# A change to a kernel

A Trainium2 kernel in raw Bass. Each change is traced through the code before it is run; then its result is given, and at the end why.

## The kernel

This version passes the check below. Parts that the changes do not touch are left out, as marked.

~~~python
from contextlib import ExitStack
import concourse.bass as bass
from concourse import mybir
F32 = mybir.dt.float32
BF16 = mybir.dt.bfloat16
F32R = mybir.dt.float32r
I32 = mybir.dt.int32
ACT = mybir.ActivationFunctionType
ALU = mybir.AluOpType
AX = mybir.AxisListType
P = 128
S = 2048
NT = S // P
BANK = 512
NC = S // BANK
NH = 16
HD = P // NH
NPIECE = 3
HIGH = -4096
PROD = 4 * HD
# ... lines 21 to 27 stand in the diff
NPROBS = 3
VW = HD + 1
PART = S * NH // P
NE, FF = 8, 256
LH, LD = 8, 64
INNER = LH * LD
NPAIR = LH // 2
WINDOW = 64
KEYS = P + WINDOW
HID = int(P * 4 * 2 / 3)
LN_EPS = 1e-5
NEG = -1e30
def chunk(c):
    return slice(c * BANK, (c + 1) * BANK)
def bank(psum, n, wide=1):
    return psum[:, n * BANK:(n + wide) * BANK]
def load_inputs(nc, psum, x, x_T, ident, loads):
    with ExitStack() as ctx:
        x_tok = ctx.enter_context(nc.sbuf_tensor("x_tok", [P, NT, P], F32))
        turned = [bank(psum, c) for c in range(NC)]
        x_in = ctx.enter_context(nc.semaphore("x_in"))
        loaded = ctx.enter_context(nc.semaphore("loaded"))
        turned_full = ctx.enter_context(nc.semaphore("turned_full"))
        x_done = ctx.enter_context(nc.semaphore("x_done"))
        block = ctx.enter_context(nc.Block())
        here, there = loads[0::2], loads[1::2]
        @block.sync
        def _(sp):
            sp.dma_start(x_tok[:, :, :], x[0].rearrange("(t p) f -> p t f", p=P)).then_inc(x_in, 16)
            sp.dma_start(ident[0], ident[1]).then_inc(x_in, 16)
            for to, source in here:
                sp.dma_start(to, source).then_inc(loaded, 16)
            sp.wait_ge(loaded, 16 * len(loads))
        @block.scalar
        def _(act):
            for to, source in there:
                act.dma_start(to, source).then_inc(loaded, 16)
        @block.tensor
        def _(pe):
            pe.wait_ge(x_in, 32)
            for t in range(NT):
                m = nc.tensor.transpose(turned[t // 4][:, t % 4 * P:(t % 4 + 1) * P], x_tok[:, t, :], ident[0])
                if t % 4 == 3:
                    m.then_inc(turned_full, 1)
        @block.vector
        def _(dve):
            for c in range(NC):
                dve.wait_ge(turned_full, c + 1)
                nc.vector.tensor_copy(x_T[:, chunk(c)], turned[c][:, :]).then_inc(x_done, 1)
# ... lines 77 to 83 left out
        block = ctx.enter_context(nc.Block())
        @block.tensor
        def _(pe):
            for t in range(NT):
                m = nc.tensor.transpose(turned[t // 4][:, t % 4 * P:(t % 4 + 1) * P], x_T[:, t * P:(t + 1) * P], ident)
                if t % 4 == 3:
                    m.then_inc(turned_full, 1)
        @block.vector
        def _(dve):
            for c in range(NC):
                dve.wait_ge(turned_full, c + 1)
                nc.vector.tensor_copy(x_tok[:, 4 * c:4 * c + 4, :], turned[c][:, :].rearrange("p (t f) -> p t f", f=P)).then_inc(tok_done, 1)
        @block.sync
        def _(sp):
            for c in range(NC):
                sp.wait_ge(tok_done, c + 1)
                sp.dma_start(out[0, c * BANK:(c + 1) * BANK, :].rearrange("(t p) f -> p t f", p=P),
                             x_tok[:, 4 * c:4 * c + 4, :]).then_inc(stored, 16)
            sp.wait_ge(stored, 16 * NC)
# ... lines 103 to 112 left out
        block = ctx.enter_context(nc.Block())
        @block.scalar
        def _(act):
            for l, (c, _) in enumerate(layers):
                nc.scalar.activation(c_silu[:, l:l + 1], c, ACT.Silu).then_inc(silu_done, 1)
        @block.tensor
        def _(pe):
            for l, (_, wmod) in enumerate(layers):
                pe.wait_ge(silu_done, l + 1)
                for n in range(6):
                    m = nc.tensor.matmul(mod_ps[:, l, n // 3, n % 3:n % 3 + 1], wmod[:, n * P:(n + 1) * P],
                                         c_silu[:, l:l + 1], start=True, stop=True)
            m.then_inc(mod_full, 1)
# ... lines 126 to 139 left out
def norm(nc, psum, name, src_T, out_T, averages, eps, scale, shift=None, add_to=None):
    centred = shift is not None
    centring, mean_rows, first_rows = averages[:, 0:P], averages[:, P:P + 32], averages[:, 2 * P:3 * P]
    with ExitStack() as ctx:
        sb = lambda n, s: ctx.enter_context(nc.sbuf_tensor(f"{name}_{n}", s, F32))
# ... lines 145 to 149 left out
        sem = lambda n: ctx.enter_context(nc.semaphore(f"{name}_{n}"))
# ... lines 151 to 159 left out
        block = ctx.enter_context(nc.Block())
        @block.tensor
        def _(pe):
            if centred:
                for c in range(NC):
                    nc.tensor.matmul(less_mean[c], centring, src_T[:, chunk(c)], start=True, stop=True).then_inc(mean_off, 1)
            pe.wait_ge(square_done, NC)
            for c in range(NC):
                last = nc.tensor.matmul(var[32 * c:32 * c + 32, :], mean_rows, square[:, chunk(c)], start=True, stop=True)
            last.then_inc(var_full, 1)
            pe.wait_ge(inv_done, 1)
            for c in range(NC):
                rows = slice(32 * c, 32 * c + 32)
                nc.tensor.matmul(spread[c], first_rows[rows, :], inv[rows, :], start=True, stop=True).then_inc(spread_full, 1)
        @block.scalar
        def _(act):
            for c in range(NC):
                if centred:
                    act.wait_ge(mean_off, c + 1)
                nc.scalar.activation(square[:, chunk(c)], less_mean[c] if centred else src_T[:, chunk(c)], ACT.Square).then_inc(square_done, 1)
            act.wait_ge(eps_set, 1)
            act.wait_ge(var_full, 1)
            nc.scalar.activation(std[:, :], var, ACT.Sqrt, bias=eps_col[:, :]).then_inc(std_done, 1)
            if centred and add_to is None:
                for c in range(NC):
                    act.wait_ge(scaled_done, c + 1)
                    nc.scalar.activation(out_T[:, chunk(c)], scaled[:, chunk(c)], ACT.Identity, bias=shift)
# ... lines 187 to 204 left out
def project(nc, psum, name, h_T, wq, wk, wv, q_dram, k_dram, v_aug, bias=None, rope=None):
    NB = 3
    with ExitStack() as ctx:
        raw = [[bank(psum, 2 * b + n) for n in range(2)] for b in range(2)]
        v_ps = [bank(psum, 4 + b) for b in range(2)]
        sb = lambda n: ctx.enter_context(nc.sbuf_tensor(f"{name}_{n}", [P, NB, BANK], F32))
        full, turn = sb("full"), sb("turn")
        piece = ctx.enter_context(nc.sbuf_tensor(f"{name}_piece", [P, NB, 2, BANK], F32))
        sem = lambda n: ctx.enter_context(nc.semaphore(f"{name}_{n}"))
# ... lines 214 to 222 left out
        block = ctx.enter_context(nc.Block())
# ... lines 224 to 240 left out
        def _(dve):
# ... lines 242 to 247 left out
            for n, (c, i) in enumerate(work):
                to, ps = full[:, n % NB, :], raw[n % 2]
# ... lines 250 to 265 left out
            for c in range(NC):
                dve.wait_ge(v_full, c + 1)
                to = v_aug[:, 4 * c:4 * c + 4, :, 0:HD]
# ... lines 269 to 275 left out
        def _(pool):
            for n in range(len(work)):
                pool.wait_ge(high_done, n + 1)
                nc.gpsimd.tensor_tensor(piece[:, n % NB, 1, :], full[:, n % NB, :], piece[:, n % NB, 0, :], ALU.subtract).then_inc(low_done, 1)
        @block.sync
        def _(sp):
            for n, (c, i) in enumerate(work):
                sp.wait_ge(low_done, n + 1)
                to = k_dram[:, :, chunk(c)] if i else q_dram[:, c]
                sp.dma_start(to.rearrange("n p s -> p n s"),
                             piece[:, n % NB, :, :]).then_inc(stored[n % NB], 16)
            for b in range(NB):
                sp.wait_ge(stored[b], 16 * len(work[b::NB]))
def divide_by_sums(nc, psum, name, z_T, den, den_rows, x_T, ident, wo=None, gate=None):
    with ExitStack() as ctx:
# ... lines 291 to 294 left out
        sem = lambda n: ctx.enter_context(nc.semaphore(f"{name}_{n}"))
# ... lines 296 to 301 left out
        block = ctx.enter_context(nc.Block())
        @block.tensor
        def _(pe):
            pe.wait_ge(inv_done, 1)
            for part in range(S // PART):
                c, at = divmod(part * PART, BANK)
# ... lines 308 to 314 left out
            else:
                pe.wait_ge(z_done, NC)
# ... lines 317 to 321 left out
                pe.wait_ge(regroup_done, NC)
# ... lines 323 to 327 left out
        def _(dve):
# ... lines 329 to 337 left out
            for c in range(NC):
                dve.wait_ge(out_full, c + 1)
                if wo is not None:
                    nc.vector.scalar_tensor_tensor(x_T[:, chunk(c)], back[c], gate, x_T[:, chunk(c)], ALU.mult, ALU.add)
                else:
                    nc.vector.tensor_tensor(z_T[:, chunk(c)], x_T[:, chunk(c)], front[c], ALU.add)
class Plan:
# ... lines 345 to 353 stand in the diff
        tiles = [[(u, qt, pr, kc, i) for qt in range(4) for pr in range(2) for kc in range(c + 1 if causal else NC) for i in range(2)]
                 for u, (g, c) in enumerate(self.units)]
        self.stream = []
        self.turn_at = []
        self.done_at = []
        for u, mine in enumerate(tiles):
            for n, tile in enumerate(mine):
                if u > 0 and n == BEHIND:
                    self.turn_at.append(len(self.stream))
                    self.stream.append((u - 1,))
                self.stream.append(tile)
            self.done_at.append(len(self.stream))
# ... lines 366 to 371 stand in the diff
    def width(self, qt, c, kc):
        return (qt + 1) * P if self.causal and kc == c else BANK
    def from_column(self, u, kb):
        return max(0, kb - 4 * self.units[u][1]) * P if self.causal else 0
    def on_diagonal(self, u, kb):
        return kb // 4 == self.units[u][1]
def attention(nc, psum, name, causal, scale, q_dram, k_dram, v_aug, z_dram, z_T, den, x_T, ident, mask=None):
    plan = Plan(causal)
    units, steps, stream = plan.units, plan.steps, plan.stream
    NU, NS = len(units), len(steps)
# ... lines 382 to 388 stand in the diff
        neg_max = [sb(f"neg_max{b}", [P, 2, 8]) for b in range(2)]
# ... lines 390 to 410 stand in the diff
        neg_done = sem("neg_done")
        high_done = sem("high_done")
        low_done = sem("low_done")
        st_full = sem("st_full")
        st_free = sem("st_free")
# ... lines 416 to 419 left out
        QIN, KIN, MIN_, ZOUT = 16 * 4, 16 * 4, 16 * 2, 16 * 4
        diagonals = [s for s, (u, kb) in enumerate(steps) if plan.on_diagonal(u, kb)]
        diag_number = {s: n for n, s in enumerate(diagonals)}
        block = ctx.enter_context(nc.Block())
        @block.sync
        def _(sp):
            def set_ones(b):
                for i in range(2):
                    row = 64 * i + PROD
                    sp.dma_start(k_rows[b][row:row + 2, :, :].rearrange("n p s -> n (p s)"), ones[:, :]).then_inc(ones_in[b], 16)
            def zero_max(u):
# ... lines 431 to 442 stand in the diff
                    for a in range(2):
                        rows = slice(64 * i + 16 * a, 64 * i + 16 * a + 16)
                        piece = q_dram[a, c].rearrange("(g i d p) s -> g i d (p s)", g=NG, i=2, p=2)[g, i]
                        sp.dma_start(q_rows[u % NQ][rows, :, :].rearrange("r p s -> r (p s)"),
                                     piece.unsqueeze(0).to_broadcast([2, HD, 2 * BANK])).then_inc(q_in[u % NQ], 16)
            def put_max(u):
                sp.wait_ge(ring_free, plan.turn_at[u] + 1)
                for i in range(2):
                    row, at = 64 * i + PROD, i * 16
                    sp.dma_start(q_rows[u % NQ][row:row + 2, :, :].rearrange("o p (t q) -> o (p t) q", q=P),
                                 max_rows[u % 2][at:at + 16, :]).then_inc(m_in[u % NQ], 16)
# ... lines 454 to 457 left out
                    h = 4 * g + j
                    sp.dma_start(z_dram[h * (HD + 1):(h + 1) * (HD + 1), chunk(c)], z_sb[u % 2][32 * j:32 * j + HD + 1, :]).then_inc(z_out[u % 2], 16)
            load_k(0)
            sp.wait_ge(fill_set, 2)
# ... lines 462 to 486 stand in the diff
            of_heads = z_dram.rearrange("(h r) s -> h r s", r=HD + 1)
            for n in range(4):
                some = slice(n * NH // 4, (n + 1) * NH // 4)
                sp.dma_start(z_T[n * P // 4:(n + 1) * P // 4, :], of_heads[some, 0:HD, :]).then_inc(z_in, 16)
# ... lines 491 to 493 left out
        def _(pool):
            for s, (u, kb) in enumerate(steps):
                if plan.on_diagonal(u, kb):
                    at = kb % 4 * P
                    for pr in range(2):
                        mine = probs[s % NPROBS][:, pr, :, at:at + P]
                        pool.wait_ge(st_free, 2 * s + pr + 1)
# ... lines 501 to 503 left out
                        else:
                            n = diag_number[s]
                            if n >= 2 and pr == 0:
                                pool.wait_ge(pv_done, diagonals[n - 2] + 1)
                            nc.gpsimd.affine_select(diag[n % 2][:, pr, :, :], mine, [[0, 2], [-1, P]], ALU.is_ge, 0.0, base=0,
                                                    channel_multiplier=1).then_inc(diag_done, 1)
        @block.vector
# ... lines 511 to 517 stand in the diff
                nc.vector.memset(one_only[:, HD:HD + 1], 1.0).then_inc(v_set, 1)
            def negate(u):
                dve.wait_ge(ring_free, plan.done_at[u])
                parts = units[u][1] + 1 if causal else NC
                nc.vector.tensor_reduce(neg_max[u % 2][:, :, :].rearrange("p i x -> p (i x)"), part_max[u % 2][:, :, 0:parts],
                                        AX.X, ALU.max, negate=True).then_inc(neg_done, 1)
# ... lines 524 to 530 left out
                                        ALU.subtract).then_inc(low_done, 1)
            for e, (u, *tile) in enumerate(stream):
                dve.wait_ge(ring_full, e + 1)
                if tile:
                    qt, pr, kc, i = tile
# ... lines 536 to 550 stand in the diff
                            negate(before)
                        if e == plan.done_at[before] + 1:
                            high(before)
                        if e == plan.done_at[before] + 2:
# ... lines 555 to 560 left out
        def _(act):
            for u in range(2):
                g, c = units[u]
                for i in range(2):
                    for a in range(2):
                        rows = slice(64 * i + 16 * a, 64 * i + 16 * a + 16)
# ... lines 567 to 571 left out
                for i in range(2):
                    row = 64 * i + PROD
                    act.dma_start(q_rows[u][row:row + 2, :, :].rearrange("n p s -> n (p s)"), zeros[:, :]).then_inc(zeros_in[u], 16)
            def take_z(u):
                act.wait_ge(pv_done, plan.first_step[u + 1])
                if u >= 2:
                    act.wait_ge(z_out[u % 2], ZOUT * (u // 2))
                nc.scalar.activation(z_sb[u % 2][:, :], z_ps[:, :], ACT.Copy).then_inc(z_free, 1)
            for s, (u, kb) in enumerate(steps):
                at = plan.from_column(u, kb)
                if s >= NPROBS:
# ... lines 583 to 629 stand in the diff
                u, kb = steps[s]
# ... lines 631 to 637 stand in the diff
                pe.wait_ge(st_free, 2 * s + 2)
                if plan.on_diagonal(u, kb):
                    pe.wait_ge(diag_done, 2 * diag_number[s] + 2)
                heads = [(j, 4 * units[u][0] + j, probs[s % NPROBS][:, j // 2, j % 2, :]) for j in range(4)]
                rows = lambda j: slice(32 * j, 32 * j + VW)
                middle = BANK if causal else min(BANK, max(0, kb - 4 * units[u][1]) * P)
                if middle < BANK:
                    for j, h, p in heads:
                        m = nc.tensor.matmul(z_ps[rows(j), middle:BANK], one_only[:, :], p[:, middle:BANK], start=first, stop=last,
                                             skip_group_check=True)
                if middle > at:
                    for j, h, p in heads:
                        m = nc.tensor.matmul(z_ps[rows(j), at:middle], v_aug[:, kb, h, :], p[:, at:middle], start=first, stop=last,
                                             skip_group_check=True)
                if not causal and plan.on_diagonal(u, kb):
                    n = diag_number[s] % 2
                    for j, h, p in heads:
# ... lines 655 to 679 stand in the diff
    with ExitStack() as ctx:
        sb = lambda n, d=F32: ctx.enter_context(nc.sbuf_tensor(f"route_{n}", [P, NT, NE], d))
        logits, is_top, order, taken, left = sb("logits"), sb("is_top"), sb("order"), [sb("first"), sb("second")], sb("left")
        share = sb("share")
        col = lambda n: ctx.enter_context(nc.sbuf_tensor(f"route_{n}", [P, NT], F32))
        top, best, gap, odds, total, w1, w2 = [col("top1"), col("top2")], col("best"), col("gap"), col("odds"), col("total"), col("w1"), col("w2")
# ... lines 686 to 688 left out
        logits_full = ctx.enter_context(nc.semaphore("logits_full"))
        rows_clear = ctx.enter_context(nc.semaphore("rows_clear"))
        step = ctx.enter_context(nc.semaphore("route_step"))
        gap_done = ctx.enter_context(nc.semaphore("gap_done"))
        odds_done = ctx.enter_context(nc.semaphore("odds_done"))
        pieces_done = ctx.enter_context(nc.semaphore("pieces_done"))
        rows_full = ctx.enter_context(nc.semaphore("rows_full"))
        wide = lambda a: a[:, :].unsqueeze(2).to_broadcast([P, NT, NE])
        block = ctx.enter_context(nc.Block())
        @block.tensor
        def _(pe):
            for t in range(NT):
                m = nc.tensor.matmul(logit_ps[:, t, :], h_T[:, t * P:(t + 1) * P], gate_w, start=True, stop=True)
            m.then_inc(logits_full, 1)
            pe.wait_ge(pieces_done, 1)
            for t in range(NT):
                m = nc.tensor.transpose(row_ps[t // 8][:, t % 8 * P:(t % 8 + 1) * P],
                                        pieces[:, t, :, :].rearrange("p n e -> p (n e)"), ident)
                if t % 8 == 7:
                    m.then_inc(rows_full, 1)
        @block.scalar
        def _(act):
            act.wait_ge(gap_done, 1)
            nc.scalar.activation(odds[:, :], gap[:, :], ACT.Exp).then_inc(odds_done, 1)
# ... lines 713 to 759 left out
def experts(nc, psum, h_T, w13, w2, w_rows, pick, y_T, x_T, gate):
    with ExitStack() as ctx:
        g_ps, u_ps, w_ps = ([bank(psum, 2 * n + b) for b in range(2)] for n in range(3))
        out_ps = bank(psum, 6)
        sb = lambda n, k: [ctx.enter_context(nc.sbuf_tensor(f"moe_{n}{b}", [P, BANK], F32)) for b in range(k)]
        silu, up, act_w = sb("silu", 2), sb("up", 2), sb("act_w", 4)
        total = sb("total", 1)[0]
        sem = lambda n: ctx.enter_context(nc.semaphore(f"moe_{n}"))
# ... lines 768 to 774 left out
        N = 2 * NE
        block = ctx.enter_context(nc.Block())
        @block.tensor
        def _(pe):
# ... lines 779 to 782 left out
            def body(c, some_before):
                at = bass.ds(c * BANK, BANK)
# ... lines 785 to 805 left out
        def _(act):
            def body(c):
                for n in range(N):
                    act.wait_ge(up_full, c * N + n + 1)
                    nc.scalar.activation(silu[n % 2][:, :], g_ps[n % 2][:, :], ACT.Silu).then_inc(silu_done, 1)
            with act.Fori(0, NC) as c:
                body(c)
# ... lines 813 to 835 left out
        block = ctx.enter_context(nc.Block())
        @block.vector
        def _(dve):
            nc.vector.tensor_copy(out_T[0:P // 2, :], src_T[0:P // 2, :])
        @block.scalar
        def _(act):
            nc.scalar.activation(out_T[P // 2:P, 1:S], src_T[P // 2:P, 0:S - 1], ACT.Copy)
        @block.gpsimd
        def _(pool):
            nc.gpsimd.memset(out_T[P // 2:P, 0:1], 0.0)
# ... lines 846 to 848 left out
def local_project(nc, psum, name, hs_T, w_in, w_v, tables, scales, pair_rows, pair_spread, q_T, k_T, v_tok, q_scale):
    with ExitStack() as ctx:
        sb = lambda n, s: ctx.enter_context(nc.sbuf_tensor(f"{name}_{n}", s, F32))
        sem = lambda n: ctx.enter_context(nc.semaphore(f"{name}_{n}"))
# ... lines 853 to 884 left out
        block = ctx.enter_context(nc.Block())
        items = [(c, n) for c in range(NC) for n in range(N)]
        @block.sync
        def _(sp):
            for c in range(NC):
                for i, w in ((0, 2), (1, 0)):
                    if c > 0:
                        sp.wait_ge(straight_done, (c - 1) * N + (i + 1) * NPAIR)
                    sp.dma_start(table[i][:, :, :], tables[:, w:w + 2, chunk(c)]).then_inc(table_in[i], 16)
# ... lines 894 to 992 left out
        def _(pool):
            for g, (c, n) in enumerate(items):
                m = n % NPAIR
                pool.wait_ge(swapped_done, g + 1)
                pool.wait_ge(straight_done, g + 1)
                if n < NPAIR and c > 0:
                    pool.wait_ge(k_done, (c - 1) * NPAIR + m + 1)
                to = k_turned[:, m, :] if n < NPAIR else q_T[:, 4 * c:4 * c + 4, m, :]
                tiles = lambda a: a if n < NPAIR else a.rearrange("p (t i) -> p t i", t=4)
                nc.gpsimd.tensor_tensor(to, tiles(straight[g % 2][:, :]), tiles(swapped[g % 2][:, :]), ALU.add).then_inc(turned, 1)
            pool.wait_ge(pad_set, 1)
def local_attend(nc, psum, name, q_T, k_T, v_tok, q_scale, w_out, bands, ident, ident_bf, x_T):
    with ExitStack() as ctx:
        sb = lambda n, s, d=F32: ctx.enter_context(nc.sbuf_tensor(f"{name}_{n}", s, d))
        sem = lambda n: ctx.enter_context(nc.semaphore(f"{name}_{n}"))
# ... lines 1008 to 1011 left out
        scale = [sb(f"scale{b}", [P, LH]) for b in range(2)]
# ... lines 1013 to 1016 left out
        probs = [sb(f"probs{b}", [P, LH, KEYS]) for b in range(2)]
# ... lines 1018 to 1040 left out
        block = ctx.enter_context(nc.Block())
# ... lines 1042 to 1073 left out
        def _(pool):
            def step(i, b, now, flip, put):
                if now:
                    t = i + 1
                    for u in range(2):
                        pool.wait_ge(inv_done, t * 2 + u + 1)
                        pool.wait_ge(exp_done, t * 2 + u + 1)
                        mine = probs[1 - b][:, heads_of(u), :]
                        nc.gpsimd.tensor_tensor(mine, mine, inv[1 - b][:, heads_of(u)].unsqueeze(2).to_broadcast([P, 4, KEYS]),
                                                ALU.mult).then_inc(share_done, 1)
            steps(pool, step)
# ... lines 1085 to 1183 left out
        def _(dve):
            def maxima(t, b, u):
                if u == 0:
                    after(dve, exp_done, (t - 1) * 2)
                    nc.vector.tensor_copy(scale[b][:, :].unsqueeze(1), q_scale[:, bass.ds(t, 1), :]).then_inc(scale_in, 1)
                dve.wait_ge(score_full, t * 2 + u + 1)
                for half in range(2):
                    nc.vector.tensor_reduce(neg_max[b][:, 4 * u + half:4 * u + half + 3:2],
                                            score[2 * half + u][:, 0:2 * KEYS].rearrange("p (h k) -> p h k", h=2),
                                            AX.X, ALU.max, negate=True).then_inc(max_done, 1)
                dve.wait_ge(scale_in, t + 1)
                dve.wait_ge(max_done, t * 4 + 2 * u + 2)
                nc.vector.tensor_tensor(bias[b][:, heads_of(u)], neg_max[b][:, heads_of(u)], scale[b][:, heads_of(u)], ALU.mult).then_inc(bias_done, 1)
# ... lines 1197 to 1200 left out
            def step(i, b, now, flip, put):
# ... lines 1202 to 1211 left out
                if put:
                    dve.wait_ge(out_full, i)
                    at = bass.ds((i - 1) * P, P)
                    nc.vector.tensor_tensor(x_T[:, at], x_T[:, at], out_ps[:, 0:P], ALU.add).then_inc(out_done, 1)
            steps(dve, step)
def feed_forward(nc, psum, name, u_T, w1, b1, w2, b2, x_T):
    parts = [min(P, HID - n * P) for n in range(-(-HID // P))]
    NP = len(parts)
    with ExitStack() as ctx:
# ... lines 1221 to 1223 left out
        sem = lambda n: ctx.enter_context(nc.semaphore(f"{name}_{n}"))
# ... lines 1225 to 1230 left out
        block = ctx.enter_context(nc.Block())
# ... lines 1232 to 1251 left out
        def _(act):
            for i, (c, n) in enumerate(work):
                act.wait_ge(up_full, i + 1)
                r = slice(0, parts[n])
                nc.scalar.activation(gelu[i % 2][r, :], g_ps[i % 2][r, :], ACT.Gelu, bias=b1[r, 1, n:n + 1]).then_inc(gelu_done, 1)
        @block.vector
        def _(dve):
            def add(c):
                dve.wait_ge(down_done, (c + 1) * NP)
                nc.vector.scalar_tensor_tensor(x_T[:, chunk(c)], out_ps[c % 2][:, :], b2, x_T[:, chunk(c)], ALU.add, ALU.add).then_inc(out_done, 1)
# ... lines 1262 to 1270 left out
def clear_semaphores(nc, first):
    last = max(nc.released_uncleared_semaphores)
    with nc.Block() as block:
        @block.gpsimd
        def _(pool):
            pool.sem_clear(range(first, last + 1))
def forward(nc, a, out):
    with ExitStack() as ctx:
        sb = lambda n, s, d=F32: ctx.enter_context(nc.sbuf_tensor(n, s, d))
        x_T, h_T, u_T = (sb(n, [P, S])[:, :] for n in ("x_T", "h_T", "u_T"))
        psum = ctx.enter_context(nc.psum_tensor("psum", [P, 8 * BANK], F32))
        q_dram = nc.dram_tensor("q_pieces", [2, NC, P, BANK], F32, kind="Internal").ap()
        k_dram = nc.dram_tensor("k_pieces", [2, P, S], F32, kind="Internal").ap()
        z_dram = nc.dram_tensor("z_heads", [NH * (HD + 1), S], F32, kind="Internal").ap()
        def held(scope, *names):
            return {n: scope.enter_context(nc.sbuf_tensor(f"{n}_sb", list(a[n].shape), a[n].dtype)) for n in names}
        full = lambda t: t[tuple(slice(None) for _ in t.shape)]
        early = held(ctx, "averages", "masks", "cols")
# ... lines 1289 to 1303 stand in the diff
            @block.scalar
            def _(act):
                for n, b in late.items():
                    act.dma_start(full(b), a[n]).then_inc(late_in, 16)
        w0, w1, w2 = early["w_attn0"], early["w_attn1"], early["w_attn2"]
# ... lines 1309 to 1324 left out
        with ExitStack() as rope:
            angle = rope.enter_context(nc.sbuf_tensor("rope_sb", [P, 2, S], F32))
            rope_in = rope.enter_context(nc.semaphore("rope_in"))
            with nc.Block() as block:
                @block.sync
                def _(sp):
                    sp.dma_start(angle[:, :, :], a["rope"]).then_inc(rope_in, 16)
                    sp.wait_ge(rope_in, 16)
# ... lines 1333 to 1338 left out
        with nc.Block() as block:
            @block.sync
            def _(sp):
                sp.wait_ge(late_in, 16 * len(late))
        w_rows = moe.enter_context(nc.sbuf_tensor("w_rows", [P, S], BF16))[:, :]
        router(nc, psum, u_T, full(late["gate_w"]), full(late["rank"]), ident_bf, w_rows)
# ... lines 1345 to 1350 stand in the diff
        divide_by_sums(nc, psum, "com2", z_T, den, den_rows, x_T, ident, w2[:, 3, :], gate_of(1, 0))
# ... lines 1352 to 1367 stand in the diff
                normed = ffn.enter_context(nc.sbuf_tensor(f"ffn{l}_T", [P, S], F32))[:, :]
                norm(nc, psum, f"lnf{l}", u_T, normed, averages, LN_EPS, cols[f"lg{l}"], cols[f"lb{l}"])
                feed_forward(nc, psum, f"ff{l}", normed, late["w_up"][:, l, :], late["b_up"][:, l], late["w_down"][:, l], cols[f"b2{l}"], h_T)
        with ExitStack() as last:
            with nc.Block() as block:
                @block.vector
                def _(dve):
                    nc.vector.scalar_tensor_tensor(x_T, h_T, gate_of(1, 1), x_T, ALU.mult, ALU.add)
# ... lines 1376 to 1381 left out
def constants():
# ... lines 1383 to 1395 left out
    pick = np.zeros((P, NE, P), bf16)
# ... lines 1397 to 1404 left out
    bands = np.stack([np.where(seen & (j >= 0), 0.0, NEG), np.where(seen, 0.0, NEG)])
    bands = np.stack([np.roll(bands, P, axis=2), bands])
# ... lines 1407 to 1420 left out
    scale = (base[None, :].astype(np.float64) ** power[:, None]).astype(f32)
    scale = np.concatenate([scale, scale], axis=1).T
    tables = np.stack([cos * scale, sin * scale, cos / scale, sin / scale], axis=1).astype(f32)
    c["tables"] = np.ascontiguousarray(np.tile(tables, (2, 1, 1)))
    return c
def layout(np, i):
# ... lines 1427 to 1430 left out
    rows = row_order()
# ... lines 1432 to 1458 left out
    for l in range(2):
        for n, s in enumerate((i["L1_ffn_q_scale"][l], i["L1_ffn_k_scale"][l])):
            one[f"scale{l}{2 * n}"] = np.tile(s, 2)
            one[f"scale{l}{2 * n + 1}"] = np.tile(s.reshape(2, -1)[::-1].reshape(-1), 2)
# ... lines 1463 to 1478 left out
~~~

## The check

Each version is built for the chip and then run in the instruction-level simulator with its race detector on. The run must end, and the outputs must be finite and agree with the reference within bounds. A version can fail by a data race, a semaphore race, a deadlock, NaN or inf, wrong values, a read of memory that it has not written, or a refusal by the build. The simulator fills memory that was never written with NaN and refuses most reads of bytes that still belong to an earlier tile.

## Change 1, to the kernel above

~~~diff
--- before.py
+++ after.py
@@ -21,7 +21,8 @@
 ROWS = PROD + 2
 NG = 4
 NQ = 4
-NRING = 3
+NSLOT = 7
+NK = 3
 BEHIND = 6
 SPARE = 10
 WARM = 256
@@ -345,9 +346,15 @@
     def __init__(self, causal):
         self.causal = causal
         if causal:
-            self.units = [(g, c) for g in range(NG) for c in (range(NC) if g % 2 == 0 else reversed(range(NC)))]
+            self.units = [(g if c % 2 else NG - 1 - g, c) for c in reversed(range(NC)) for g in range(NG)]
         else:
             self.units = [(g, c) for g in range(NG) for c in range(NC)]
+        self.k_loads = []
+        self.k_load_of = []
+        for g, c in self.units:
+            if not self.k_loads or self.k_loads[-1] != g:
+                self.k_loads.append(g)
+            self.k_load_of.append(len(self.k_loads) - 1)
         self.blocks = [4 * (c + 1) if causal else NT for g, c in self.units]
         self.steps = [(u, kb) for u in range(len(self.units)) for kb in range(self.blocks[u])]
         self.first_step = [sum(self.blocks[:u]) for u in range(len(self.units) + 1)]
@@ -366,6 +373,21 @@
         self.turn_at.append(len(self.stream))
         self.stream.append((len(tiles) - 1,))
         self.begun_at = [next(e for e, item in enumerate(self.stream) if item[0] == u and len(item) > 1) for u in range(len(tiles))]
+        self.owners = []
+        self.slot_of = {}
+        done = self.take_maxima(0, self.issued_by(0, 0))
+        for n, (u, kb) in enumerate(self.steps):
+            for pr in range(2):
+                for i in range(2):
+                    self.take(("scores", n, pr, i))
+                done = self.take_maxima(done, self.issued_by(u, (kb + (pr + 1) / 2) / self.blocks[u]))
+    def take(self, owner):
+        self.slot_of[owner] = len(self.owners)
+        self.owners.append(owner)
+    def take_maxima(self, done, count):
+        for e in range(done, count):
+            self.take(("maxima", e))
+        return max(done, count)
     def issued_by(self, u, share):
         at = [min(len(self.stream), t + 1 + SPARE) for t in self.turn_at] + [len(self.stream)]
         return at[u] + round((at[u + 1] - at[u]) * share)
@@ -382,7 +404,7 @@
     with ExitStack() as ctx:
         sb = lambda n, s, d=F32: ctx.enter_context(nc.sbuf_tensor(f"{name}_{n}", s, d))
         sem = lambda n: ctx.enter_context(nc.semaphore(f"{name}_{n}"))
-        k_rows = [sb(f"k_rows{b}", [P, 2, S]) for b in range(2)]
+        k_rows = [sb(f"k_rows{b}", [P, 2, S]) for b in range(NK)]
         q_rows = [sb(f"q_rows{b}", [P, 2, BANK]) for b in range(NQ)]
         probs = [sb(f"probs{b}", [P, 2, 2, BANK]) for b in range(NPROBS)]
         part_max = [sb(f"part_max{b}", [P, 16, 4]) for b in range(2)]
@@ -390,21 +412,19 @@
         max_pieces = [sb(f"max_pieces{b}", [P, 2, 2, 8]) for b in range(2)]
         max_rows = [sb(f"max_rows{b}", [32, P]) for b in range(2)]
         z_sb = [sb(f"z_sb{b}", [P, BANK]) for b in range(2)]
-        masked = [sb(f"masked{b}", [P, BANK], BF16) for b in range(NRING)] if causal else None
+        masked = [sb(f"masked{b}", [P, BANK], BF16) for b in range(4)] if causal else None
         diag = None if causal else [sb(f"diag{b}", [P, 2, 2, P]) for b in range(2)]
         one_only = None if causal else sb("one_only", [P, VW])
         ones, zeros = sb("ones", [16, BANK]), sb("zeros", [16, P])
-        st = [bank(psum, 2 * pr, 2).rearrange("p (i q) -> p i q", i=2) for pr in range(2)]
-        ring = [bank(psum, 4 + b) for b in range(NRING)]
-        z_ps = bank(psum, 7)
-        k_in = [sem(f"k_in{b}") for b in range(2)]
+        slot = lambda owner: plan.slot_of[owner] % NSLOT
+        z_ps = bank(psum, NSLOT)
+        k_in = [sem(f"k_in{b}") for b in range(NK)]
         q_in = [sem(f"q_in{b}") for b in range(NQ)]
         m_in = [sem(f"m_in{b}") for b in range(NQ)]
         z_out = [sem(f"z_out{b}") for b in range(2)]
         fill_set = sem("fill_set")
-        ones_in = [sem(f"ones_in{b}") for b in range(2)]
+        ones_in = [sem(f"ones_in{b}") for b in range(NK)]
         zeros_in = [sem(f"zeros_in{b}") for b in range(NQ)]
-        z_clear = sem("z_clear")
         v_set = sem("v_set")
         ring_full = sem("ring_full")
         ring_free = sem("ring_free")
@@ -431,12 +451,13 @@
                 for i in range(2):
                     row = 64 * i + PROD
                     sp.dma_start(q_rows[u % NQ][row:row + 2, :, :].rearrange("n p s -> n (p s)"), zeros[:, :]).then_inc(zeros_in[u % NQ], 16)
-            def load_k(g):
+            def load_k(n):
+                g, b = plan.k_loads[n], n % NK
                 for i in range(2):
                     for a in range(2):
                         rows = slice(64 * i + 16 * a, 64 * i + 16 * a + 16)
-                        sp.dma_start(k_rows[g % 2][rows, :, :].rearrange("r p s -> r (p s)"),
-                                     k_dram.rearrange("n (g i d p) s -> g i n d (p s)", g=NG, i=2, p=2)[g, i]).then_inc(k_in[g % 2], 16)
+                        sp.dma_start(k_rows[b][rows, :, :].rearrange("r p s -> r (p s)"),
+                                     k_dram.rearrange("n (g i d p) s -> g i n d (p s)", g=NG, i=2, p=2)[g, i]).then_inc(k_in[b], 16)
             def load_q(u):
                 g, c = units[u]
                 for i in range(2):
@@ -462,25 +483,28 @@
             set_ones(0)
             load_q(2)
             zero_max(2)
+            load_k(1)
+            set_ones(1)
             put_max(0)
             load_q(3)
             zero_max(3)
             for u, (g, c) in enumerate(units):
+                if u == 0:
+                    load_k(2)
+                    set_ones(2)
                 if u + 1 < NU:
                     put_max(u + 1)
-                if u == 0:
-                    load_k(1)
-                    set_ones(1)
                 if u > 0:
                     store_z(u - 1)
-                last_of_group = u + 1 == NU or units[u + 1][0] != g
-                if u + NQ < NU or (last_of_group and g + 2 < NG):
+                n = plan.k_load_of[u]
+                more_k = (u + 1 == NU or plan.k_load_of[u + 1] != n) and n + NK < len(plan.k_loads)
+                if u + NQ < NU or more_k:
                     sp.wait_ge(st_full, 2 * plan.first_step[u + 1])
                 if u + NQ < NU:
                     zero_max(u + NQ)
                     load_q(u + NQ)
-                if last_of_group and g + 2 < NG:
-                    load_k(g + 2)
+                if more_k:
+                    load_k(n + NK)
             store_z(NU - 1)
             for b in range(2):
                 sp.wait_ge(z_out[b], ZOUT * (NU // 2))
@@ -511,7 +535,6 @@
         def _(dve):
             nc.vector.memset(zeros[:, :], 0.0).then_inc(fill_set, 1)
             nc.vector.memset(ones[:, :], 1.0).then_inc(fill_set, 1)
-            nc.vector.memset(z_ps[:, :], 0.0).then_inc(z_clear, 1)
             nc.vector.memset(v_aug[:, :, :, HD:HD + 1], 1.0).then_inc(v_set, 1)
             if not causal:
                 nc.vector.memset(one_only[:, 0:HD], 0.0).then_inc(v_set, 1)
@@ -536,15 +559,18 @@
                     c = units[u][1]
                     w = plan.width(qt, c, kc)
                     column = part_max[u % 2][:, (2 * i + pr) * 4 + qt, kc:kc + 1]
+                    tile = bank(psum, slot(("maxima", e)))
                     if causal and kc == c:
-                        nc.vector.tensor_tensor_reduce(masked[e % NRING][:, 0:w], ring[e % NRING][:, 0:w], mask[:, BANK - w:BANK], 1.0, NEG,
+                        if e >= 4:
+                            dve.wait_ge(ring_free, e - 3)
+                        nc.vector.tensor_tensor_reduce(masked[e % 4][:, 0:w], tile[:, 0:w], mask[:, BANK - w:BANK], 1.0, NEG,
                                                        ALU.add, ALU.max, column).then_inc(ring_free, 1)
                     else:
-                        nc.vector.tensor_reduce(column, ring[e % NRING][:, 0:w], AX.X, ALU.max).then_inc(ring_free, 1)
+                        nc.vector.tensor_reduce(column, tile[:, 0:w], AX.X, ALU.max).then_inc(ring_free, 1)
                 else:
                     if u >= 2:
                         dve.wait_ge(m_in[(u - 2) % NQ], MIN_ * ((u - 2) // NQ + 1))
-                    nc.vector.tensor_copy(max_rows[u % 2][:, :], ring[e % NRING][0:32, 0:P]).then_inc(ring_free, 1)
+                    nc.vector.tensor_copy(max_rows[u % 2][:, :], bank(psum, slot(("maxima", e)))[0:32, 0:P]).then_inc(ring_free, 1)
                 for before in range(NU):
                     if before < NU - 1:
                         if e == plan.done_at[before]:
@@ -583,47 +609,61 @@
                     act.wait_ge(pv_done, s - NPROBS + 1)
                 for pr in range(2):
                     act.wait_ge(st_full, 2 * s + pr + 1)
-                    nc.scalar.activation(probs[s % NPROBS][:, pr, :, at:BANK], st[pr][:, :, at:BANK], ACT.Exp, scale=scale).then_inc(st_free, 1)
+                    mine, a, b = probs[s % NPROBS], slot(("scores", s, pr, 0)), slot(("scores", s, pr, 1))
+                    if b == a + 1:
+                        both = bank(psum, a, 2).rearrange("p (i q) -> p i q", i=2)
+                        nc.scalar.activation(mine[:, pr, :, at:BANK], both[:, :, at:BANK], ACT.Exp, scale=scale).then_inc(st_free, 1)
+                    else:
+                        nc.scalar.activation(mine[:, pr, 0, at:BANK], bank(psum, a)[:, at:BANK], ACT.Exp, scale=scale)
+                        nc.scalar.activation(mine[:, pr, 1, at:BANK], bank(psum, b)[:, at:BANK], ACT.Exp, scale=scale).then_inc(st_free, 1)
                     if pr == 0 and u > 0 and kb == 2:
                         take_z(u - 1)
             take_z(NU - 1)
         @block.tensor
         def _(pe):
             issued = [0]
+            def slot_is_free(n):
+                if n >= 0:
+                    kind, *which = plan.owners[n]
+                    if kind == "maxima":
+                        pe.wait_ge(ring_free, which[0] + 1)
+                    else:
+                        pe.wait_ge(st_free, 2 * which[0] + which[1] + 1)
             def maxima(count):
                 for e in range(issued[0], count):
                     u, *tile = stream[e]
+                    n = plan.slot_of[("maxima", e)]
+                    to = bank(psum, n % NSLOT)
                     if tile:
                         qt, pr, kc, i = tile
                         g, c = units[u]
+                        b = plan.k_load_of[u] % NK
                         if e == plan.begun_at[u]:
                             pe.wait_ge(q_in[u % NQ], QIN * (u // NQ + 1))
                             pe.wait_ge(zeros_in[u % NQ], 32 * (u // NQ + 1))
-                            if u == 0 or units[u - 1][0] != g:
-                                pe.wait_ge(k_in[g % 2], KIN * (g // 2 + 1))
-                                pe.wait_ge(ones_in[g % 2], 32)
-                        if e >= NRING:
-                            pe.wait_ge(ring_free, e - NRING + 1)
+                            pe.wait_ge(k_in[b], KIN * (plan.k_load_of[u] // NK + 1))
+                            pe.wait_ge(ones_in[b], 32)
+                        slot_is_free(n - NSLOT)
                         w = plan.width(qt, c, kc)
                         rows = slice(64 * i, 64 * i + ROWS)
-                        nc.tensor.matmul(ring[e % NRING][:, 0:w], q_rows[u % NQ][rows, pr, qt * P:(qt + 1) * P].bitcast(F32R),
-                                         k_rows[g % 2][rows, pr, kc * BANK:kc * BANK + w].bitcast(F32R), start=True, stop=True,
+                        nc.tensor.matmul(to[:, 0:w], q_rows[u % NQ][rows, pr, qt * P:(qt + 1) * P].bitcast(F32R),
+                                         k_rows[b][rows, pr, kc * BANK:kc * BANK + w].bitcast(F32R), start=True, stop=True,
                                          skip_group_check=True).then_inc(ring_full, 1)
                     else:
                         pe.wait_ge(low_done, u + 1)
-                        pe.wait_ge(ring_free, e - NRING + 1)
-                        nc.tensor.transpose(ring[e % NRING][0:32, 0:P], max_pieces[u % 2][:, :, :, :].rearrange("p i n x -> p (i n x)"),
+                        slot_is_free(n - NSLOT)
+                        nc.tensor.transpose(to[0:32, 0:P], max_pieces[u % 2][:, :, :, :].rearrange("p i n x -> p (i n x)"),
                                             ident).then_inc(ring_full, 1)
                 issued[0] = max(issued[0], count)
             def scores(s, pr):
                 u, kb = steps[s]
-                g, c = units[u]
+                b = plan.k_load_of[u] % NK
                 at = plan.from_column(u, kb)
-                if s > 0:
-                    pe.wait_ge(st_free, 2 * (s - 1) + pr + 1)
                 for i in range(2):
+                    n = plan.slot_of[("scores", s, pr, i)]
+                    slot_is_free(n - NSLOT)
                     rows = slice(64 * i, 64 * i + ROWS)
-                    m = nc.tensor.matmul(st[pr][:, i, at:BANK], k_rows[g % 2][rows, pr, kb * P:(kb + 1) * P].bitcast(F32R),
+                    m = nc.tensor.matmul(bank(psum, n % NSLOT)[:, at:BANK], k_rows[b][rows, pr, kb * P:(kb + 1) * P].bitcast(F32R),
                                          q_rows[u % NQ][rows, pr, at:BANK].bitcast(F32R), start=True, stop=True, skip_group_check=True)
                 m.then_inc(st_full, 1)
             def products(s):
@@ -631,7 +671,6 @@
                 at = plan.from_column(u, kb)
                 first, last = kb == 0, kb == plan.blocks[u] - 1
                 if s == 0:
-                    pe.wait_ge(z_clear, 1)
                     pe.wait_ge(v_set, 1 if causal else 3)
                 if first and u > 0:
                     pe.wait_ge(z_free, u)
@@ -655,25 +694,29 @@
                         m = nc.tensor.matmul(z_ps[32 * j:32 * j + HD, middle:middle + P], v_aug[:, kb, h, 0:HD], diag[n][:, j // 2, j % 2, :],
                                              start=False, stop=last, skip_group_check=True)
                 m.then_inc(pv_done, 1)
-            def warm():
-                nc.tensor.matmul(st[1][:, 0, 0:WARM], ident, x_T[:, 0:WARM], start=True, stop=True, skip_group_check=True)
-            first = plan.issued_by(0, 0)
-            for count in range(2, first + 1, 2):
+            def keep_busy(n):
+                at = n % 2 * WARM
+                nc.tensor.matmul(z_ps[:, at:at + WARM], ident, x_T[:, 0:WARM], start=True, stop=True, skip_group_check=True)
+            opening = plan.issued_by(0, 0)
+            for count in range(2, opening + 1, 2):
                 maxima(count)
-                if count > first - 14:
-                    warm()
-            maxima(first)
-            for n in range(10):
-                warm()
+                if count > opening - 10:
+                    keep_busy(count // 2)
+            maxima(opening)
+            for n in range(3):
+                keep_busy(n)
             for s, (u, kb) in enumerate(steps):
                 if kb == 0:
                     pe.wait_ge(m_in[u % NQ], MIN_ * (u // NQ + 1))
                 scores(s, 0)
+                maxima(plan.issued_by(u, (kb + 0.5) / plan.blocks[u]))
                 scores(s, 1)
-                maxima(plan.issued_by(u, (kb + 0.5) / plan.blocks[u]))
+                maxima(plan.issued_by(u, (kb + 1) / plan.blocks[u]))
                 if s >= 2:
                     products(s - 2)
-                maxima(plan.issued_by(u, (kb + 1) / plan.blocks[u]))
+                else:
+                    for n in range(3):
+                        keep_busy(n)
             products(NS - 2)
             products(NS - 1)
 def router(nc, psum, h_T, gate_w, rank, ident, w_rows):
@@ -1289,15 +1332,22 @@
         mod = sb("mod", [P, 2, 2, 3])
         gated = sb("gated", [P, 2])
         ident = sb("ident_sb", [P, P])[:, :]
-        late = held(ctx, "w_in", "w_v", "w_out", "pair_rows", "pair_spread", "bands", "w_up", "b_up", "w_down")
+        weights = sb("weights", [P, 6 * 1024])
+        late = held(ctx, "pair_rows", "pair_spread", "bands", "w_up", "b_up", "w_down")
         attend = ctx.enter_context(ExitStack())
         z_T = u_T
         v_aug = attend.enter_context(nc.sbuf_tensor("v_aug", [P, NT, NH, VW], F32))
         den = attend.enter_context(nc.sbuf_tensor("den", [P, PART], F32))[:, :]
         early.update(held(attend, "den_rows", "mask_max", "wmods", "cs", "w_attn0", "bv0", "w_attn1", "w_attn2"))
         moe = ctx.enter_context(ExitStack())
-        late.update(held(moe, "gate_w", "rank", "pick", "w13", "w2"))
+        late.update(held(moe, "gate_w", "rank", "pick"))
+        late["w13"] = weights[:, 0:4096].rearrange("p (e f) -> p e f", e=NE)
+        late["w2"] = weights[:, 4096:6144].rearrange("p (e n h) -> p e n h", e=NE, n=2)
+        local = {"w_in": weights[:, 0:4096].rearrange("p (l a m o) -> p l a m o", l=2, a=4, m=NPAIR),
+                 "w_v": weights[:, 4096:5120].rearrange("p (l d) -> p l d", l=2),
+                 "w_out": weights[:, 5120:6144].rearrange("p (l m o) -> p l m o", l=2, m=NPAIR)}
         late_in = ctx.enter_context(nc.semaphore("late_in"))
+        local_in = ctx.enter_context(nc.semaphore("local_in"))
         first_sem = nc.free_semaphores[0]
         load_inputs(nc, psum, a["x"], x_T, (ident, a["ident"]), [(full(b), a[n]) for n, b in early.items()])
         with nc.Block() as block:
@@ -1345,6 +1395,11 @@
         experts(nc, psum, u_T, late["w13"], late["w2"], w_rows, late["pick"], h_T, x_T, gate_of(0, 1))
         moe.close()
         clear_semaphores(nc, first_sem)
+        with nc.Block() as block:
+            @block.scalar
+            def _(act):
+                for n, b in local.items():
+                    act.dma_start(full(b), a[n]).then_inc(local_in, 16)
         norm(nc, psum, "ln1a", x_T, h_T, averages, LN_EPS, scale_of(1, 0), shift_of(1, 0))
         project(nc, psum, "proj2", h_T, w2[:, 0, :], w2[:, 1, :], w2[:, 2, :], q_dram, k_dram, v_aug)
         attention(nc, psum, "att2", True, P ** -0.5, q_dram, k_dram, v_aug, z_dram, z_T, den, x_T, ident, mask_max)
@@ -1352,16 +1407,20 @@
         norm(nc, psum, "ln1b", x_T, h_T, averages, LN_EPS, scale_of(1, 1), shift_of(1, 1))
         attend.close()
         clear_semaphores(nc, first_sem)
+        with nc.Block() as block:
+            @block.sync
+            def _(sp):
+                sp.wait_ge(local_in, 16 * len(local))
         for l in range(2):
             shift_tokens(nc, f"shift{l}a", h_T, u_T)
-            with ExitStack() as local:
-                hold = lambda n, s: local.enter_context(nc.sbuf_tensor(f"local{l}_{n}", s, F32))
+            with ExitStack() as layer:
+                hold = lambda n, s: layer.enter_context(nc.sbuf_tensor(f"local{l}_{n}", s, F32))
                 q_local, k_local = hold("q_T", [P, NT, NPAIR, P]), hold("k_T", [P, NPAIR, WINDOW + S])
                 v_local, q_scale = hold("v_tok", [P, 1 + NT, INNER]), hold("q_scale", [P, NT, LH])
-                local_project(nc, psum, f"lproj{l}", u_T, late["w_in"][:, l], late["w_v"][:, l, :], a["tables"],
+                local_project(nc, psum, f"lproj{l}", u_T, local["w_in"][:, l], local["w_v"][:, l, :], a["tables"],
                               [cols[f"scale{l}{n}"] for n in range(4)], full(late["pair_rows"]), full(late["pair_spread"]),
                               q_local, k_local, v_local, q_scale)
-                local_attend(nc, psum, f"latt{l}", q_local, k_local, v_local, q_scale, late["w_out"][:, l],
+                local_attend(nc, psum, f"latt{l}", q_local, k_local, v_local, q_scale, local["w_out"][:, l],
                              [[late["bands"][:, half, i] for i in range(2)] for half in range(2)], ident, ident_bf, h_T)
             shift_tokens(nc, f"shift{l}b", h_T, u_T)
             with ExitStack() as ffn:
~~~

### Trace

1. The diff in order:
   - Constants: `NRING` becomes `NSLOT = 7`, and `NK = 3` is new.
   - Plan: the causal unit order changes, and `k_loads`, `k_load_of`, `owners` and `slot_of` are added.
   - Buffers: three `k_rows`, four `masked`, banks 0 to 6 as one rotating pool, `z_ps` in bank 7, and `z_clear` gone.
   - Sync queue: `load_k` goes by load number, with reordered prefetches.
   - Vector: the memset of `z_ps` is gone, and a `ring_free` wait guards `masked`.
   - Scalar: the Exp may split in two.
   - Tensor: `slot_is_free`, and `keep_busy` into `z_ps`.
   - forward: one `weights` tensor serves the experts and later the local layers, with the semaphore `local_in`.

2. Does the planned slot order equal the issue order? The plan takes the opening maxima. For each step it then takes scores pr 0, maxima to `(kb + 0.5)`, scores pr 1 and maxima to `(kb + 1)`. The tensor code issues `scores(s, 0)`, `maxima(... kb + 0.5)`, `scores(s, 1)`, `maxima(... kb + 1)`. The floats are the same. The opening loop issues in twos up to the same count. The last count is `len(self.stream)`. The orders agree.

3. Is a slot reused too soon? Owner n waits for owner n-7, which had the same bank. For maxima e the wait is `ring_free >= e + 1`. For scores (s, pr) it is `st_free >= 2s + pr + 1`. Each semaphore has one incrementing engine in queue order. A turn item is also kind "maxima", and its `tensor_copy` increments `ring_free`. The old wait on `2 * (s - 1) + pr + 1` guarded the fixed `st` banks, which no longer exist. Each bank has one owner at a time, so no two engines meet in one.

4. The split Exp: slots a and b are consecutive modulo 7, so only a=6, b=0 splits; otherwise a is at most 5 and the two-bank view stays inside banks 0 to 6. In the split case only the second activation increments `st_free`. Can a reader see the first half unfinished? The Trainium skill's page on TensorE calls the ScalarE queue strict FIFO, and its PSUM page says engine-attached updates fire on completion. The second instruction's increment therefore follows the first one's work. This is the thinnest ordering in the change, but it holds.

5. `masked`: previously the ring of three chained e to e-3. Now e uses `masked[e % 4]` after `ring_free >= e - 3`, meaning items 0 to e-4 are complete. For e=4 it waits for 1, which is item 0. The reuse is covered. `max_pieces[u % 2]` is rewritten only after Vector has waited for the `ring_full` of the turn of u-2, since that item was already processed.

6. `z_ps` without the memset: Scalar copies all 128 rows, while products write only rows 32j to 32j+8. Who writes the others? `keep_busy` multiplies by the 128-wide `ident`, so it covers all rows, and n parity selects columns 0:256 and 256:512. `for n in range(3)` before the steps gives n=0,1,2, so both halves are written with finite x data. The extra calls at s=0 and s=1 precede `products(0)`, issued at s=2. That product has kb=0, `at`=0 and `start=True` over 512 columns, so bits set by `keep_busy` do not leak into the sum. For non-causal kb=0, `middle`=0, again one full write. Later products never meet `keep_busy`.

7. K loads, causal. The g sequence is 0,1,2,3,3,2,1,0,0,1,2,3,3,2,1,0, giving 13 loads, with `k_load_of` 0,1,2,3,3,4,5,6,6,7,8,9,9,10,11,12. The opening count is `turn_at[0]+11`, which reaches unit 1 and needs load 1. That load is issued before `put_max(0)`, so there is no cycle. During unit 0 the maxima reach unit 2 and need load 2, issued before `put_max(1)`. Load 3 follows `st_full >= 2 * first_step[1]`. It is needed in unit 1, for unit 3. A middle case: unit 5 is load 4, and it needs unit 7's load 6, issued after unit 4, the last of load 3. The last case, load 12, follows unit 12 (load 9) and is needed in unit 13. These hold.

8. Can a K load overwrite rows being read? Load n+3 starts after all scores of the last unit of load n. The maxima of that unit preceded those scores, and matmuls complete in order. `k_in[b]` waits for 64*(n//3+1), and load n+3's increments come only after that wait was passed. The ones rows 32 and 33 (and 96, 97) are outside the loaded rows; `ones_in` is 32 once per buffer. Non-causal has four loads; load 3 follows unit 3 and is used at unit 12.

9. Other deadlocks. Exp of step s needs `pv_done >= s - 2`, that is `products(s-3)`, issued in iteration s-1. `take_z(u-1)` comes after the first Exp of kb=2 and needs the products of the prior unit's last step, issued at kb=1. The product needing `z_free` comes later in the same iteration kb=2, after both score pairs. A slot wait in the maxima between the pairs asks at most for Exp (s, 0), whose `st_full` is already signalled. The turn item waits for `low_done`, produced at `done_at + 2`, and items up to `done_at + 5` are issued ahead of it. For the last unit the Vector branch is in left-out lines that the diff does not alter. `put_max(u+1)` needs `turn_at[u+1]`, issued by the end of unit u. No cycle appears.

10. Unit order elsewhere: the initial q loads use `units[u]`, stores use (g, c), and diagonals come from `units`. 16 tiles for c=0 exceed `BEHIND`=6, and 4 blocks exceed kb=2. The order is not baked in on any printed line.

11. `weights`: w13 takes 4096 columns and w2 2048; w_in 4096, w_v 1024 and w_out 1024 sum to 6144. Late loads finish at `late_in`, before the router. The local loads are issued after the experts' block and `moe.close()`, and `weights` belongs to `ctx`, so its bytes stay held. `local_in` is allocated before `first_sem` is taken, so no clear touches it, and sync waits 48 before the local layers. The inputs' declarations are left out. The experts use fp32 tiles around them, and the shapes multiply out.

12. Space: attention 1 gains 16 KiB of K and loses 24 KiB of weights. Attention 2 gains 17 KiB with `masked`, but attention 1 held 24 KiB more than attention 2 before, plus `diag`. So the new attention peak stays below the old one. The local phase is unchanged at 24 KiB.

13. Weighing: no fault follows from a printed line. The riskiest new access is the read of a reused score bank or split Exp half, closed by `slot_is_free(n - NSLOT)` and the in-order `st_free` increment. The unwritten `z_ps` rows are closed by the three `keep_busy` calls. The forecast is that the version passes.

Verdict before the run: it passes the check (chance of passing: 83 in 100).

### Result

The version passed the check. It also gave the right result on a Trainium2 chip.

## Why change 1 passed

A near version deadlocked:

~~~text
DeadlockException: Deadlock detected!
simulate(): machine quiescent with 34 timeline(s) still parked — deadlock:
  core 0 I-11138: parked on SemWait { wait: SyncWait { sync_type: semaphore, id: 230, ant_name: Some("att1_ring_free"), wait_mode: sem_ge_imm, wait_value: Some(71), wait_reg: None }, receive_overhead_ns: 0 }
  core 0 I-11419: parked on SemWait { wait: SyncWait { sync_type: semaphore, id: 235, ant_name: Some("att1_st_free"), wait_mode: sem_ge_imm, wait_value: Some(25), wait_reg: None }, receive_overhead_ns: 35 }
[cut]
~~~

From that version to this one:

~~~diff
--- before.py
+++ after.py
@@ -484,14 +484,15 @@
             load_q(2)
             zero_max(2)
+            load_k(1)
+            set_ones(1)
             put_max(0)
             load_q(3)
             zero_max(3)
             for u, (g, c) in enumerate(units):
+                if u == 0:
+                    load_k(2)
+                    set_ones(2)
                 if u + 1 < NU:
                     put_max(u + 1)
-                if u == 0:
-                    for b in range(1, NK):
-                        load_k(b)
-                        set_ones(b)
                 if u > 0:
                     store_z(u - 1)
~~~

The place most easily broken is the K prefetch under the new causal order. The near version's run shows it. Unit 0 has 64 tiles (items 0 to 63). Items 64 to 69 belong to unit 1, and the turn of unit 0 is item 70. `put_max(0)` therefore waits for `ring_free` 71, the parked value.

In the causal order unit 1 has g=1 and needs load 1, so PE needs `k_in[1]` before item 64. The near version issued `load_k(1)` on the same sync queue only after `put_max(0)` and `put_max(1)`, which closes the cycle. The waiter on 71 is likely sync. The `st_free` 25 wait fits Pool at its first diagonal, step 12, which is where c=3 comes first, so att1 is likely causal.

This version issues `load_k(1)` and `set_ones(1)` before `put_max(0)`, and `load_k(2)` before `put_max(1)`. The latter waits for 136, past items 129 to 134 of unit 2. Moving only load 1 would leave that second cycle (not run).

The deciding rule comes from the code: a queue blocked in a wait cannot issue the load that the awaited work needs.

The trace in hindsight. Step 7 decided it: "That load is issued before `put_max(0)`, so there is no cycle", and it placed load 2 before `put_max(1)`. Recounted, its 13 loads and `k_load_of` are right, as are step 9's `done_at + 5` and step 11's 6144 columns and 48.

Step 12 is false in part: attention 1 held more "plus `diag`". If att1 is meant, the message points to a causal plan, so it has no `diag` and grows 17 KiB: 16 of K and 1 for the fourth `masked`. That call is left out, so the step rested on a guess. The 24 KiB saved still exceeds 17.

The last-unit part of step 9 rested on left-out lines. The pass settles the doubts on build space and deadlock.

To carry over. When a new unit order changes K groups sooner, check that each K load is issued before any wait on the same queue for maxima, including the few look-ahead tiles of the next unit, that need that load.
